# A change to a kernel

A Trainium2 kernel in raw Bass. Each change is traced through the code before it is run; then its result is given, and at the end why.

## The inputs

From the reference program:

~~~python
kernel_name = 'mk_seq_postln_d1_jaxref_r8_3568e0'
~~~

The reference program's inputs, by name, type and shape:

~~~text
L0_attn_x: float32 [2, 1024, 128]
L0_attn_Wq: float32 [128, 128]
L0_attn_bq: float32 [128]
L0_attn_Wk: float32 [128, 128]
L0_attn_bk: float32 [128]
L0_attn_Wv: float32 [128, 128]
L0_attn_bv: float32 [128]
L0_attn_Wo: float32 [128, 128]
L0_attn_bo: float32 [128]
L0_attn_Wpk: float32 [128, 128]
L0_attn_bpk: float32 [128]
L0_attn_Wpq: float32 [128, 128]
L0_attn_bpq: float32 [128]
L0_attn_rel_emb: float32 [128, 128]
L0_ffn_W1: float32 [8, 128, 256]
L0_ffn_b1: float32 [8, 256]
L0_ffn_W3: float32 [8, 128, 256]
L0_ffn_b3: float32 [8, 256]
L0_ffn_W2: float32 [8, 256, 128]
L0_ffn_b2: float32 [8, 128]
L0_ffn_Wg: float32 [128, 8]
L0_ffn_bg: float32 [8]
L0_ffn_Wf: float32 [128, 128]
L0_ffn_bf: float32 [128]
~~~

## The kernel

This version passes the check below. Parts that the changes do not touch are left out, as marked.

~~~python
import concourse.bass as bass
from concourse import mybir
from contextlib import ExitStack
F32 = mybir.dt.float32
BF16 = mybir.dt.bfloat16
F32R = mybir.dt.float32r
ALU = mybir.AluOpType
ACT = mybir.ActivationFunctionType
AX_X = mybir.AxisListType.X
B, T, D = 2, 1024, 128
H, DK = 16, 8
P = 128
NT = T // P
UNITS = B * H
# ... lines 15 to 18 left out
QH = 512
SCALE = 1.0 / 24.0 ** 0.5
LOW = -3.0e38
NE, HID = 8, 256
EPS = 1e-5
B_L, A_L, B_R, A_R, BASE_ROWS, M_ROW, T_ROWS = 48, 51, 54, 57, 60, 126, 128
# ... lines 25 to 28 left out
def head_mask(nc, pool, mask, sem, done):
    nc.gpsimd.memset(mask[:], 1.0).then_inc(sem, 1)
    pool.wait_ge(sem, done + 1)
    nc.gpsimd.affine_select(out=mask[:], in_=mask[:], compare_op=ALU.is_ge, fill=0.0, base=0,
                            pattern=[[-DK, H]], channel_multiplier=1).then_inc(sem, 1)
    pool.wait_ge(sem, done + 2)
    nc.gpsimd.affine_select(out=mask[:], in_=mask[:], compare_op=ALU.is_ge, fill=0.0, base=DK - 1,
                            pattern=[[DK, H]], channel_multiplier=-1).then_inc(sem, 1)
    pool.wait_ge(sem, done + 3)
def load_parts(sp, scratch, u, order, dst, done):
    if order is Q_ORDER:
        for r0, reps, part in ((0, 3, 0), (24, 2, 1), (40, 1, 2)):
            sp.dma_start(dst[r0:r0 + 8 * reps], bass.AP(scratch, (u * 3 + part) * DK * T,
                                                        [[0, reps], [T, DK], [1, T]])).then_inc(done, 16)
    else:
        for r0, parts in ((0, 3), (24, 2), (40, 1)):
            sides = [[0, 2]] if len(dst.shape) == 3 else []
            sp.dma_start(dst[r0:r0 + 8 * parts], bass.AP(scratch, u * 3 * DK * T,
                                                         [[T, parts * DK]] + sides + [[1, T]])).then_inc(done, 16)
def split_parts(keep):
    room = keep["probs"][:].rearrange("p n q -> p (n q)").bitcast(BF16)
    return room, [room[:, w * 3 * B * T:(w + 1) * 3 * B * T].rearrange("p (k t) -> p k t", k=3) for w in range(2)]
def store_parts(queue, scr, keep, which, b):
    parts = split_parts(keep)[1]
    for part in range(3):
        dst = bass.AP(scr[("qparts", "kparts")[which]], (b * H * 3 + part) * DK * T,
                      [[3 * DK * T, H], [T, DK], [1, T]])
        queue.dma_start(dst, parts[which][:, part, b * T:(b + 1) * T]).then_inc(keep["parts_stored"][b], 16)
def prologue(nc, a, scr, keep):
    ctx = ExitStack()
    with ctx:
        def sb(name, shape, dt=F32):
            return ctx.enter_context(nc.sbuf_tensor(name, shape, dt))
        def sem(name):
            return ctx.enter_context(nc.semaphore(name))
# ... lines 64 to 68 left out
        xT = sb("xT", [P, B * T])
# ... lines 70 to 72 left out
        qk = sb("qk", [P, 2, B * T])
        rest = sb("rest", [P, 3, T])
# ... lines 75 to 79 left out
        ends = sb("ends", [P, 2, 2 * H])
        far = sb("far", [P, T])
        farparts = room[:, 6 * B * T:6 * B * T + 3 * T].rearrange("p (k t) -> p k t", k=3)
        zrow = room[0:6, 6 * B * T + 3 * T:6 * B * T + 4 * T]
        zeros = sb("zeros", [P, S])
        hmask = sb("hmask", [P, H])
        ps = [ctx.enter_context(nc.psum_tensor(f"pp{i}", [P, QH], F32)) for i in range(8)]
        x_in, w_in, b_in, brow_in = sem("x_in"), sem("w_in"), sem("b_in"), sem("brow_in")
        masks, turned = sem("masks"), sem("turned")
        ident_ready, zero_ready = sem("ident_ready"), sem("zero_ready")
        pe_bank, copied = sem("pe_bank"), sem("copied")
        first_part, rest_done, second_part = sem("first_part"), sem("rest_done"), sem("second_part")
# ... lines 92 to 98 left out
        block = ctx.enter_context(nc.Block())
# ... lines 100 to 102 left out
        def table_rows(queue, which, order, done):
            for r, part in enumerate(order):
# ... lines 105 to 134 left out
        def _(pool):
# ... lines 136 to 163 left out
            for half, bound in ((0, HALF), (1, HALF + S)):
# ... lines 165 to 168 left out
                pool.wait_ge(masks, 10 + half)
# ... lines 170 to 177 left out
            nc.gpsimd.memset(keep["kst"][:], 1.0).then_inc(rows_set, 1)
            pool.wait_ge(rows_set, 2)
            nc.gpsimd.memset(keep["qst"][0:ONES_ROWS], 1.0).then_inc(rows_set, 1)
            pool.wait_ge(rows_set, 3)
            nc.gpsimd.memset(keep["qst"][ONES_ROWS:T_ROWS], 0.0).then_inc(rows_set, 1)
# ... lines 183 to 186 left out
            for dst in (keep["kst"][B_R:B_R + 6, :, 0, :], keep["kst"][B_L:B_L + 6, :, 1, :],
                        keep["qst"][BASE_ROWS:ONES_ROWS, :, :]):
                rows = dst.shape[0]
                pool.dma_start(dst, zrow[0:rows, :].unsqueeze(1).to_broadcast([rows, 4, T])).then_inc(keep["rows_in"], 16)
# ... lines 191 to 315 left out
        def _(v):
# ... lines 317 to 321 left out
            def rest_parts(src, rem, out, done):
                step(nc.vector.tensor_tensor(rem, src, out[0], ALU.subtract))
                step(nc.vector.tensor_copy(out[1], rem))
                nc.vector.tensor_tensor(out[2], rem, out[1], ALU.subtract).then_inc(done, 1)
            def rest_of(c):
# ... lines 327 to 329 left out
                nc.vector.tensor_tensor(rest[:, c % 3, :], chunk_src(*CHUNKS[c]), chunk_part(*CHUNKS[c], 0),
                                        ALU.subtract).then_inc(rest_done, 1)
            def third(c):
                v.wait_ge(rest_done, c + 1)
                v.wait_ge(second_part, c + 1)
                nc.vector.tensor_tensor(chunk_part(*CHUNKS[c], 2), rest[:, c % 3, :], chunk_part(*CHUNKS[c], 1),
                                        ALU.subtract).then_inc(split, 1)
# ... lines 337 to 383 left out
def gate_part(nc, step, t, b, part, done):
# ... lines 385 to 389 left out
    if part == 0:
        step(nc.vector.tensor_reduce(gmax, logit, AX_X, ALU.max))
        nc.vector.tensor_tensor(logit, logit, gmax.unsqueeze(2).to_broadcast([P, NT, NE]), ALU.subtract).then_inc(done, 1)
# ... lines 393 to 411 left out
def up_weights(keep):
    w3, w1 = (keep["raw"][i][:].rearrange("p a t s -> p (a t s)").rearrange("p (e h) -> p e h", e=NE) for i in range(2))
    flat = lambda x, r: x.rearrange(r)[:, 0:NE * HID].rearrange("p (e h) -> p e h", e=NE)
    w3_hi = flat(keep["tab"][:].rearrange("p a h s -> p (a h s)").bitcast(F32R), "p f -> p f")
    w1_hi = flat(keep["rawqk"][:].rearrange("p a t -> p (a t)").bitcast(F32R), "p f -> p f")
    w3_lo = flat(keep["skew0"][:].bitcast(F32R), "p t c -> p (t c)")
    w1_lo = flat(keep["pskew0"][:].bitcast(F32R), "p a c -> p (a c)")
    return w3, w1, w3_hi, w1_hi, w3_lo, w1_lo
def attention(nc, a, scr, keep):
    ctx = ExitStack()
    with ctx:
        def sb(name, shape, dt=F32):
            return ctx.enter_context(nc.sbuf_tensor(name, shape, dt))
        def sem(name):
            return ctx.enter_context(nc.semaphore(name))
        ident, identb, swap = keep["ident"], keep["identb"], keep["swap"]
        tab = keep["tab"]
        qst, kst = ([keep[n][:, i] for i in range(4)] for n in ("qst", "kst"))
# ... lines 430 to 440 left out
        probs = keep["probs"]
# ... lines 442 to 444 left out
        mrow = sb("mrow", [2 * NT, P], BF16)
        pvs = [sb(f"pvs{i}", [P, QH]) for i in range(2)]
# ... lines 447 to 452 stand in the diff
        misc = ctx.enter_context(nc.psum_tensor("misc", [P, QH], F32))
        misc_b = misc[:].bitcast(BF16)
        zeroed = sem("zeroed")
# ... lines 456 to 462 left out
        nat_done, near_done, far_done = sem("nat_done"), sem("near_done"), sem("far_done")
# ... lines 464 to 466 left out
        t_done, exp_done = sem("t_done"), sem("exp_done")
# ... lines 468 to 473 left out
        def natural_pieces(t):
            lo, hi = near_cols(t)
            edge = t * P + HALF
            pieces = []
            for at, c0, c1, side in ((0, lo, edge, 0), (edge - lo, edge, hi, 1), (hi - lo, 0, lo, 0), (hi, hi, T, 1)):
                while c1 > c0:
                    n = min(c1 - c0, QH - at % QH)
                    if pieces and at % QH and pieces[-1][2:] == (c0, side):
# ... lines 482 to 486 left out
        def slots():
            return range(-SLOTS_BEFORE, UNITS + SLOTS_AFTER)
        def unit(u):
            return 0 <= u < UNITS
        def rel_count(u, kind):
            return 2 * (u - 1) + kind + 1
        LAG = 5
# ... lines 494 to 499 stand in the diff
        RAW_AT = {1: 0, 2: 1, 3: 2, 4: 3}
        EARLY = SLOTS_BEFORE
        PROJ_AT = {H + 2: ("context", 0), H + 3: ("project", 0), H + 4: ("context", 1), H + 5: ("project", 1),
                   H + 9: ("tokens", 0), H + 10: ("tokens", 1), H + 11: ("gates", 0)}
        ROOT_AT, NORM_AT, LOW_AT = H + 7, H + 8, H + 12
        mv, stats, rstd = keep["mv"], keep["stats"], keep["rstd"]
        x_hi, x_lo = keep["x_hi0"], keep["x_lo0"]
        p_done, p_copied, p_read = sem("p_done"), sem("p_copied"), sem("p_read")
# ... lines 508 to 514 stand in the diff
        def wait_projected(eng, s):
            if s - 1 in PROJ_AT:
# ... lines 517 to 523 left out
        block = ctx.enter_context(nc.Block())
        @block.sync
        def _(sp):
            sp.wait_ge(keep["parts_stored"][0], 16 * 6)
            for s in slots():
# ... lines 529 to 540 left out
                if unit(u):
# ... lines 542 to 547 left out
                    for kind, dst in enumerate((qst[i][A_L:A_L + 3], qst[i][A_R:A_R + 3], kst[i][B_L:B_L + 3, 0],
                                                kst[i][B_R:B_R + 3, 1])):
                        row = ((u // H) * 4 + kind) * H + u % H
                        sp.dma_start(dst, bass.AP(scr["far"], row * 3 * T, [[T, 3], [1, T]])).then_inc(done, 16)
                u = s + 1
                if unit(u):
# ... lines 554 to 564 left out
                    if u >= 2:
                        sp.wait_ge(near_done, NT * (u - 1))
                        sp.wait_ge(nat_done, NT * (u - 1))
# ... lines 568 to 577 left out
            w3, w1 = up_weights(keep)[0:2]
            for kind in range(2):
                sp.wait_ge(skew_out[kind], 16 * UNITS)
# ... lines 581 to 590 left out
        def _(pool):
# ... lines 592 to 620 left out
            for s in slots():
# ... lines 622 to 624 left out
                if NORM_AT <= s < NORM_AT + 2:
                    g = s - NORM_AT
                    pool.wait_ge(b0_inv, 1)
                    for i in range(4 * g, 4 * g + 4):
                        nc.gpsimd.tensor_scalar(keep["xb"][:, i, :], keep["xb"][:, i, :], mv[:, i, 0:1], rstd[:, i:i + 1],
                                                ALU.subtract, ALU.mult).then_inc(b0_norm, 1)
                if LOW_AT <= s < LOW_AT + 2:
                    g = s - LOW_AT
                    tiles = slice(4 * g, 4 * g + 4)
                    pool.wait_ge(p_done, len(PROJ_AT))
                    pool.wait_ge(p_copied, 4)
                    nc.gpsimd.tensor_tensor(x_lo[:, tiles, :], keep["ctx"][:, tiles, :], x_hi[:, tiles, :], ALU.subtract)\
                        .then_inc(keep["lo0_done"], 1)
                if s == BIAS_AT:
# ... lines 639 to 641 left out
                    nc.gpsimd.tensor_tensor(x, x, keep["bf"][:].unsqueeze(1).to_broadcast([P, NT, D]), ALU.add)\
                        .then_inc(keep["x1_bf0"], 1)
                if not unit(u):
                    if unit(s):
# ... lines 646 to 657 stand in the diff
                    if kind == 1 and unit(s):
                        set_v(s)
                    if u == 0:
                        continue
# ... lines 662 to 670 left out
                    nc.gpsimd.tensor_tensor(r[:, kind], r[:, kind], fix[:], ALU.subtract).then_inc(rel_done, 1)
        @block.tensor
        def _(pe):
            def natural(u, t):
# ... lines 675 to 685 left out
                if n >= 2:
                    pe.wait_ge(near_done, n - 1)
                    pe.wait_ge(far_done, n - 1)
                o, q, k = nat[t % 2], qst[u % 4], kst[u % 4]
                pk = pskew[u % 2]
                lo, hi = near_cols(t)
# ... lines 692 to 696 left out
                c, x = t * P - lo, HALF + t // 2 * 2 * S + HALF
# ... lines 698 to 708 left out
                                            start=False, stop=True, is_transpose=True, skip_group_check=True)
                last.then_inc(nat_done, 1)
# ... lines 711 to 724 stand in the diff
                n0, n1 = max(h0, (kt - 1) * P), min(h1, (kt + 2) * P)
                for side, c0, c1 in ((1, h0, min(h1, (kt - 1) * P)), (0, max(h0, (kt + 2) * P), h1)):
# ... lines 727 to 730 left out
                if n1 > n0:
                    for qt, x0 in ((kt - 1, 2 * P), (kt, P), (kt + 1, 0)):
                        c = qt * P
                        if h0 <= c < h1 and 0 <= qt < NT:
                            last = nc.tensor.matmul(o[:, c - h0:c - h0 + P], G[:, qt, x0:x0 + P],
                                                    ident[:], start=first, stop=True,
# ... lines 737 to 742 stand in the diff
                        natural(s, t)
                    if t == MT_AT and unit(s - 1):
# ... lines 745 to 749 left out
                        elif unit(s + 1):
# ... lines 751 to 758 left out
                    if t in PV_AT:
                        lag, g = PV_AT[t]
                        u = s - lag
                        if unit(u):
                            pe.wait_ge(exp_done, 16 * u + 4 * g + 4)
# ... lines 764 to 766 left out
                                pe.wait_ge(pv_copied, u)
                            for j in range(4):
# ... lines 769 to 774 stand in the diff
                        if unit(s + 2):
                            pe.wait_ge(raw_copied, 4 * (s + 2) + 4)
                        elif unit(s - 1):
# ... lines 778 to 783 left out
                    if t in RAW_AT and unit(s + 2):
                        u, r = s + 2, RAW_AT[t]
                        kind, half = r // 2, r % 2
# ... lines 787 to 802 left out
                if s in PROJ_AT:
                    kind, g = PROJ_AT[s]
                    pe.wait_ge(fin_step, 2 * (s - 2) + 1)
                    if kind == "context":
                        pe.wait_ge(fin_done, H)
                        for i in range(4):
                            last = nc.tensor.transpose(misc[:, i * P:(i + 1) * P], keep["ctx"][:, 4 * g + i, :], ident[:])
# ... lines 810 to 812 left out
                            last = nc.tensor.matmul(misc[:, i * P:(i + 1) * P], keep["ctx"][:, 4 * g + i, :],
                                                    keep["woT"][:], start=True, stop=True)
# ... lines 815 to 822 left out
                            last = nc.tensor.matmul(misc[:, i * NE:(i + 1) * NE], keep["ctx"][:, i, :], keep["wg"][:],
                                                    start=True, stop=True)
                    last.then_inc(p_done, 1)
        @block.scalar
        def _(act):
            for s in slots():
                for t in range(NT):
                    if t == MT_AT and unit(s - 1):
# ... lines 831 to 836 left out
                        act.dma_start(qst[u % 4][M_ROW:T_ROWS, :].rearrange("r (t c) -> r t c", c=P), mrow[:])\
                            .then_inc(m_rows, 16)
                    u, tiles = t_tiles(s, t)
                    for n in tiles:
                        g = 16 * u + n
                        act.wait_ge(t_done, g + 1)
                        if g == 0:
                            for b in range(B):
                                act.wait_ge(keep["parts_stored"][b], 16 * 6)
                            act.wait_ge(keep["far_stored"], 16)
# ... lines 847 to 853 stand in the diff
                        lo, hi = near_cols(i)
                        g = near[u % 2][:, i, lo - (i - 1) * P:hi - (i - 1) * P]
                        nc.scalar.activation(g, g, ACT.Identity, bias=m_hat[:, i:i + 1]).then_inc(sub_act, 1)
                    if t == PVS_AT and unit(s - 2):
# ... lines 858 to 862 left out
                    if t in RAW_AT and unit(s + 2):
                        u, r = s + 2, RAW_AT[t]
                        kind, half = r // 2, r % 2
# ... lines 866 to 868 left out
                        bank = (misc, tps[0], tps[1], pv)[r] if u < EARLY else misc
                        nc.scalar.activation(raw[u % 2][:, kind, 4 * half:4 * half + 4, :].rearrange("p t s -> p (t s)"),
                                             bank[:], ACT.Copy).then_inc(raw_copied, 1)
# ... lines 872 to 877 stand in the diff
                    if kind == "tokens":
                        nc.scalar.activation(x_hi[:, 4 * g:4 * g + 4, :].rearrange("p t d -> p (t d)"), misc[:], ACT.Copy)
# ... lines 880 to 882 left out
        def _(v):
# ... lines 884 to 886 left out
            for kind, (mask, col) in enumerate(((keep["cmask"], S - 1), (keep["pmask"], 0))):
# ... lines 888 to 895 left out
                nc.vector.tensor_tensor(r[:, kind], r[:, kind], tmp, ALU.subtract).then_inc(rel_early, 1)
# ... lines 897 to 915 left out
                nc.vector.tensor_tensor(keep["ctx"][:, b * NT:(b + 1) * NT, h * DK:(h + 1) * DK],
                                        csum[:, :, 0:DK], crec[:].unsqueeze(2).to_broadcast([P, NT, DK]),
                                        ALU.mult).then_inc(fin_done, 1)
            for s in slots():
                for t in range(NT):
                    if unit(s):
                        u = s
                        v.wait_ge(nat_done, NT * u + t + 1)
# ... lines 924 to 929 left out
                        lo, hi = near_cols(t)
                        x0 = lo - (t - 1) * P
                        x1 = x0 + hi - lo
                        nc.vector.tensor_tensor_reduce(out=near[u % 2][:, t, x0:x1], in0=nat[t % 2][:, 0:hi - lo],
                                                       in1=skew[u % 2][:, t, x0:x1], scale=1.0, scalar=LOW,
                                                       op0=ALU.add, op1=ALU.max,
                                                       accum_out=st[:, t, 0:1]).then_inc(near_done, 1)
                        nc.vector.reduce_max(st[:, t, 1:2], nat[t % 2][:, hi - lo:T], AX_X).then_inc(far_done, 1)
# ... lines 938 to 952 left out
                    for part in GATE_AT.get((s, t), ()):
                        if part == 0:
                            v.wait_ge(p_read, p_before(UNITS, ("project", "gates")))
                        if part == 1:
                            v.wait_ge(g0_exp, 1)
                        if part == 2:
                            v.wait_ge(rel_done, rel_count(UNITS - 1, 1))
# ... lines 960 to 962 left out
                    if s == UNITS and t == 3:
                        w3, w1, w3_hi, w1_hi = up_weights(keep)[0:4]
                        v.wait_ge(keep["w_in2"], 32)
# ... lines 966 to 971 stand in the diff
                            v.wait_ge(m_hat_done, u + 1)
                        for i in SUB_AT[t]:
                            lo, hi = near_cols(i)
                            g = near[u % 2][:, i, lo - (i - 1) * P:hi - (i - 1) * P]
                            nc.vector.tensor_scalar(g, g, m_hat[:, i:i + 1], None, ALU.add).then_inc(sub_done, 1)
                if unit(s):
                    v.wait_ge(near_done, NT * (s + 1))
                    v.wait_ge(far_done, NT * (s + 1))
# ... lines 980 to 1002 left out
def ffn(nc, a, scr, keep, out):
    ctx = ExitStack()
    NTOK = B * NT
    GROUPS = NTOK // 4
    PAIRS = 3
    with ctx:
        def sb(name, shape, dt=F32):
            return ctx.enter_context(nc.sbuf_tensor(name, shape, dt))
        def sem(name):
            return ctx.enter_context(nc.semaphore(name))
        ident = keep["ident"]
        w3_hi, w1_hi, w3_lo, w1_lo = up_weights(keep)[2:6]
        x_hi, x_lo = ([keep[n + "0"], sb(n + "1", [P, NT, P], F32R)] for n in ("x_hi", "x_lo"))
# ... lines 1016 to 1026 left out
        stats, mv, rstd, logit, epsc = (keep[n] for n in ("stats", "mv", "rstd", "logit", "epsc"))
# ... lines 1028 to 1032 left out
        h3b = [sb(f"h3b{i}", [P, QH]) for i in range(2)]
        hg = [sb(f"hg{i}", [P, 2, QH]) for i in range(2)]
        hf = [sb(f"hf{i}", [P, 2, QH]) for i in range(2)]
        h_hi, h_lo = (sb(n, [P, PAIRS, 2, QH], F32R) for n in ("h_hi", "h_lo"))
        gated = [sb(f"gated{i}", [P, QH]) for i in range(2)]
        weight = keep["probs"]
        warm = sb("warm", [P, 1])
        ps = [ctx.enter_context(nc.psum_tensor(f"pf{i}", [P, QH], F32)) for i in range(8)]
        UP = 5
        DOWN, SIDE = (5, 6), 7
        w_gate, b_up = keep["w_gate"], keep["b_up"]
        w2_in = [sem(f"w2_in{i}") for i in range(2)]
        w2_hi_done, w2_lo_done = sem("w2_hi_done"), sem("w2_lo_done")
# ... lines 1046 to 1048 left out
        st_done, x_lo_rest = sem("st_done"), sem("x_lo_rest")
        x1T, x1T_c, lg, lgc = sem("x1T"), sem("x1T_c"), sem("lg"), sem("lgc")
# ... lines 1051 to 1057 stand in the diff
        od_act, od_pool, od_last, stored = (sem(n) for n in ("od_act", "od_pool", "od_last", "stored"))
        block = ctx.enter_context(nc.Block())
# ... lines 1060 to 1065 stand in the diff
            for e in (0, 1, 2, 3, 4, NE, 5, 6, 7):
                entries.append((g, e, PER_GROUP * g + (14 if e == NE else 2 * e + DOWN_LAG)))
        ENTRY = {(g, e): k for k, (g, e, _) in enumerate(entries)}
# ... lines 1069 to 1081 left out
        def reused(eng, pair):
            if pair >= PAIRS:
# ... lines 1084 to 1100 stand in the diff
            return halves[g // HALF_G][:, i:i + 4, :]
        def tile1(g, i):
            return 4 * (g - HALF_G) + i
        @block.sync
        def _(sp):
            w2v = a["L0_ffn_W2"].rearrange("e (c p) o -> p e c o", p=P)
            for i in range(2):
                part = slice(i * NE // 2, (i + 1) * NE // 2)
                sp.dma_start(w2[:, part], w2v[:, part]).then_inc(w2_in[i], 16)
            def weights(g):
                half = g % HALF_G
                if g >= HALF_G:
                    sp.wait_ge(mixed, NE * (g - HALF_G + 1))
                for e0, e1, done in ((0, 2, g_first[half]), (2, NE, g_rest[half])):
                    src = bass.AP(scr["gates"], ((g // HALF_G) * NE + e0) * NT * P + 4 * half * P,
                                  [[0, P], [NT * P, e1 - e0], [1, QH]])
                    sp.dma_start(weight[:, NE * half + e0:NE * half + e1, :], src).then_inc(done, 16)
# ... lines 1118 to 1138 left out
        def _(pool):
            def low(n):
                wait_high(pool, n)
                if n // 2 < LAST // 2:
                    pool.wait_ge(hfd, n // 2 + 1)
# ... lines 1144 to 1146 left out
                nc.gpsimd.tensor_tensor(h_lo[:, pair % PAIRS, c, :], hf[pair % 2][:, c, :], h_hi[:, pair % PAIRS, c, :],
                                        ALU.subtract).then_inc(lod, 1)
# ... lines 1149 to 1153 left out
            for m in range(LAST):
                low(m)
                if m in LOW_M:
# ... lines 1157 to 1159 left out
                    nc.gpsimd.tensor_tensor(group(x_lo, g), xT[:, i:i + 4, :], group(x_hi, g), ALU.subtract).then_inc(x_lo_rest, 1)
# ... lines 1161 to 1166 left out
            for i in range(NT, NT + 4):
                nc.gpsimd.tensor_scalar(y[:, i, :], y[:, i, :], mv[:, i, 0:1], rstd[:, i:i + 1],
                                        ALU.subtract, ALU.mult).then_inc(od_pool, 1)
        @block.tensor
        def _(pe):
# ... lines 1172 to 1181 left out
            def down_entry(k):
# ... lines 1183 to 1191 left out
                else:
# ... lines 1193 to 1195 left out
                    hi, lo = h_hi[:, pair % PAIRS], h_lo[:, pair % PAIRS]
# ... lines 1197 to 1215 left out
            pe.wait_ge(keep["w_hi_done"], 2)
            pe.wait_ge(keep["w_lo_done"], 2)
            pe.wait_ge(keep["lo0_done"], 2)
            for n, (g, e, c) in enumerate(units):
# ... lines 1220 to 1222 left out
                if n in GWT_AT:
                    b = GWT_AT[n]
# ... lines 1225 to 1228 left out
                        pe.wait_ge(lgc, 1)
                    nc.tensor.transpose(ps[SIDE][0:NT * NE, 0:P], gwx[:, b].rearrange("p e t -> p (e t)"), ident[:])\
# ... lines 1231 to 1236 stand in the diff
                        else:
                            pe.wait_ge(hgd, (j - UP) // 2 + 1)
                    o, cols = ps[j % UP], slice(c * P, (c + 1) * P)
                    nc.tensor.matmul(o[:], w_h[:, e, cols], x_h, start=True, stop=False)
                    nc.tensor.matmul(o[:], w_l[:, e, cols], x_h, start=False, stop=False)
                    nc.tensor.matmul(o[:], w_h[:, e, cols], x_l, start=False, stop=True).then_inc(up, 1)
# ... lines 1243 to 1286 left out
        def _(act):
            def flat(x):
                return x.rearrange("p t d -> p (t d)")
            def silu_high(pair):
                act.wait_ge(hgd, 2 * pair + 2)
                reused(act, pair)
                nc.scalar.activation(h_hi[:, pair % PAIRS], hg[pair % 2][:], ACT.Silu).then_inc(hid, 1)
            def silu_full(pair):
                if pair >= 2:
                    act.wait_ge(lod, 2 * (pair - 1))
                nc.scalar.activation(hf[pair % 2][:], hg[pair % 2][:], ACT.Silu).then_inc(hfd, 1)
            def silu_last(c):
                pair = LAST // 2
                act.wait_ge(hgd, 2 * pair + c + 1)
                if c == 0:
                    reused(act, pair)
                nc.scalar.activation(h_hi[:, pair % PAIRS, c, :], hg[pair % 2][:, c, :], ACT.Silu).then_inc(last_hi, 1)
# ... lines 1304 to 1310 stand in the diff
                    b = GWT_AT[n]
                    act.wait_ge(gwTd, b + 1)
                    nc.scalar.activation(gwT[b][:], ps[SIDE][0:NT * NE, 0:P], ACT.Copy).then_inc(gwTc, 1)
                act.wait_ge(up, 2 * n + 1)
                if n >= 2:
                    act.wait_ge(hgd, n - 1)
                nc.scalar.activation(h3b[n % 2][:], ps[2 * n % UP][:], ACT.Identity, bias=b3[:, e, c:c + 1])\
                    .then_inc(h3c, 1)
                if n in CONTEXT_AT:
# ... lines 1320 to 1322 left out
                    nc.scalar.activation(flat(xT[:, i:i + 4, :]), ps[SIDE][:], ACT.Copy).then_inc(ctxT_c, 1)
                if n in TOKENS_AT:
# ... lines 1325 to 1328 left out
                    nc.scalar.activation(flat(xT[:, i:i + 4, :]), ps[SIDE][:], ACT.Copy).then_inc(x1T_c, 1)
# ... lines 1330 to 1333 left out
                if n == ROOT_AT:
                    act.wait_ge(rs, 2)
                    nc.scalar.activation(rstd[:, NT:NTOK], mv[:, NT:NTOK, 1], ACT.Sqrt, bias=epsc[:]).then_inc(rt, 1)
                if n == NORM_AT:
                    act.wait_ge(rr, 1)
                if NORM_AT <= n < NORM_AT + 4:
                    for i in range(NT + 2 * (n - NORM_AT), NT + 2 * (n - NORM_AT) + 2):
                        nc.scalar.activation(x1[:, i, :], y[:, i, :], ACT.Identity, bias=nmr[:, i:i + 1],
                                             scale=rstd[:, i:i + 1]).then_inc(x1_done, 1)
                if n == GATES_AT + 2:
                    act.wait_ge(glog, 1)
                    nc.scalar.activation(gate[:, NT:NTOK, :], logit[:, NT:NTOK, :], ACT.Exp).then_inc(gexp, 1)
# ... lines 1346 to 1351 left out
            nc.scalar.activation(rstd[:, 0:i], mv[:, 0:i, 1], ACT.Sqrt, bias=epsc[:]).then_inc(rt2, 1)
            act.wait_ge(rr2, 1)
            for j in range(NT):
                nc.scalar.activation(y[:, j, :], y[:, j, :], ACT.Identity, bias=nmr[:, j:j + 1],
                                     scale=rstd[:, j:j + 1]).then_inc(od_act, 1)
            act.wait_ge(rs2, GROUPS)
            nc.scalar.activation(rstd[:, i:NTOK], mv[:, i:NTOK, 1], ACT.Sqrt, bias=epsc[:]).then_inc(rt2, 1)
        @block.vector
        def _(v):
# ... lines 1361 to 1378 left out
            def output(g, bank):
                v.wait_ge(fin, g + 1)
                if g == 0:
                    v.wait_ge(keep["x1_bf0"], 1)
# ... lines 1383 to 1386 left out
            def weigh(k):
# ... lines 1388 to 1391 left out
                half, use = g % HALF_G, g // HALF_G + 1
                v.wait_ge(g_first[half] if e < 2 else g_rest[half], 16 * use)
# ... lines 1394 to 1396 left out
                nc.vector.tensor_tensor(dst, ps[DOWN[k % 2]][:], weight[:, NE * half + e, :], ALU.mult).then_inc(mixed, 1)
# ... lines 1398 to 1414 left out
            for n, (g, e, c) in enumerate(units):
                v.wait_ge(h3c, n + 1)
                v.wait_ge(up, 2 * n + 2)
                if n >= 4:
                    v.wait_ge(hid, n // 2 - 1)
                    v.wait_ge(hfd, n // 2 - 1)
                nc.vector.scalar_tensor_tensor(out=hg[n // 2 % 2][:, c, :], in0=ps[(2 * n + 1) % UP][:], scalar=b1[:, e, c:c + 1],
                                               in1=h3b[n % 2][:], op0=ALU.add, op1=ALU.mult).then_inc(hgd, 1)
                if n < 4:
                    half = slice((n % 2) * NE // 2, (n % 2 + 1) * NE // 2)
                    if n < 2:
                        v.wait_ge(w2_in[n], 16)
                        nc.vector.tensor_copy(w2_hi[:, half], w2[:, half]).then_inc(w2_hi_done, 1)
                    else:
                        v.wait_ge(w2_hi_done, n - 1)
                        nc.vector.tensor_tensor(w2_lo[:, half], w2[:, half], w2_hi[:, half], ALU.subtract).then_inc(w2_lo_done, 1)
# ... lines 1431 to 1482 left out
            for i in range(NTOK - 4, NTOK):
                nc.vector.tensor_scalar(y[:, i, :], y[:, i, :], mv[:, i, 0:1], rstd[:, i:i + 1],
                                        ALU.subtract, ALU.mult).then_inc(od_last, 1)
# ... lines 1486 to 1489 left out
def build(nc, a, out):
    scr = {
        "qparts": nc.dram_tensor("qparts", [UNITS, 3, DK, T], BF16, kind="Internal"),
        "kparts": nc.dram_tensor("kparts", [UNITS, 3, DK, T], BF16, kind="Internal"),
        "far": nc.dram_tensor("far_rows", [P, 3, T], BF16, kind="Internal"),
        "tab": nc.dram_tensor("pos_parts", [3, P, 2 * S], BF16, kind="Internal"),
        "gates": nc.dram_tensor("gates_by_expert", [B, NT * NE, P], F32, kind="Internal"),
        "ring": nc.dram_tensor("skew_ring", [2, 2, NT * P, 2 * S], F32, kind="Internal"),
    }
    ctx = ExitStack()
    with ctx:
        keep = {}
        for name, shape, dt in (("ident", [P, P], F32), ("swap", [P, P], F32), ("identb", [P, P], BF16), ("cmask", [P, S], F32),
                                ("pmask", [P, S], F32), ("woT", [P, P], F32), ("bo_row", [P, D], F32),
                                ("xb", [P, B * NT, D], F32),
                                ("v", [P, B * NT, D], F32),
                                ("ctx", [P, B * NT, D], F32)):
            keep[name] = ctx.enter_context(nc.sbuf_tensor(name, shape, dt))
        keep["probs"] = ctx.enter_context(nc.sbuf_tensor("probs", [P, 16, QH], F32))
        keep["tab"] = ctx.enter_context(nc.sbuf_tensor("tab", [P, 2, H, S], BF16))
        keep["rawqk"] = ctx.enter_context(nc.sbuf_tensor("rawqk", [P, 4, T], BF16))
        keep["raw"] = [ctx.enter_context(nc.sbuf_tensor(f"raw{i}", [P, 2, NT, S], F32)) for i in range(2)]
        keep["skew0"] = ctx.enter_context(nc.sbuf_tensor("skew0", [P, NT, NEAR], F32))
        keep["pskew0"] = ctx.enter_context(nc.sbuf_tensor("pskew0", [P, 2, 2 * (HALF + NT // 2 * S)], F32))
        for name, shape in (("b1", [P, NE, 2]), ("b3", [P, NE, 2]), ("wg", [P, NE]), ("bg", [P, NE])):
            keep[name] = ctx.enter_context(nc.sbuf_tensor(name, shape, F32))
        NTOK = B * NT
        for name, shape in (("stats", [P, NTOK, 6]), ("mv", [P, NTOK, 2]), ("rstd", [P, NTOK]), ("epsc", [P, 1]),
# ... lines 1518 to 1520 left out
            keep[name] = ctx.enter_context(nc.sbuf_tensor(name, shape, F32))
# ... lines 1522 to 1528 stand in the diff
            keep["qst"] = stacks.enter_context(nc.sbuf_tensor("qst", [T_ROWS, 4, T], BF16))
            keep["kst"] = stacks.enter_context(nc.sbuf_tensor("kst", [T_ROWS, 4, 2, T], BF16))
            for n, name in enumerate(("rawq", "rawk")):
                keep[name] = [keep["rawqk"][:, 2 * n + i, :] for i in range(2)]
            keep["parts_stored"] = [stacks.enter_context(nc.semaphore(f"parts_stored{b}")) for b in range(B)]
            keep["far_stored"] = stacks.enter_context(nc.semaphore("far_stored"))
            keep["rows_in"] = stacks.enter_context(nc.semaphore("rows_in"))
            keep["raw_in"] = [stacks.enter_context(nc.semaphore(f"raw_in{i}")) for i in range(2)]
# ... lines 1537 to 1552 left out
~~~

## The check

Each version is built for the chip and then run in the instruction-level simulator with its race detector on. The run must end, and the outputs must be finite and agree with the reference within bounds. A version can fail by a data race, a semaphore race, a deadlock, NaN or inf, wrong values, a read of memory that it has not written, or a refusal by the build. The simulator fills memory that was never written with NaN and refuses most reads of bytes that still belong to an earlier tile.

## Change 1, to the kernel above

~~~diff
--- before.py
+++ after.py
@@ -447,6 +447,7 @@
         m_hat = sb("m_hat", [P, NT])
         csum = sb("csum", [P, NT, DK + 1])
         crec = sb("crec", [P, NT])
+        warm = sb("warm_silu", [P, 1])
         nat = [ctx.enter_context(nc.psum_tensor(f"nat{i}", [P, T], F32)) for i in range(2)]
         tps = [ctx.enter_context(nc.psum_tensor(f"tps{i}", [P, QH], F32)) for i in range(2)]
         pv = ctx.enter_context(nc.psum_tensor("pv", [P, QH], F32))
@@ -494,6 +495,13 @@
         def t_tiles(s, t):
             u, i = (s - 1, t - LAG) if t >= LAG else (s - 2, t + NT - LAG)
             return (u, (2 * i, 2 * i + 1)) if unit(u) else (u, ())
+        DRAIN = 16 * (UNITS - 2) + 2 * (NT - LAG)
+        UP_AT = {4: 0, 5: 1}
+        def score_bank(g):
+            if g < DRAIN or (g - DRAIN) % 4 < 2:
+                return tps[g % 2][:]
+            c = (g - DRAIN) % 4 - 2
+            return nat[1][:, c * QH:(c + 1) * QH]
         PV_AT = {7: (1, 0), 1: (2, 1), 3: (2, 2), 5: (2, 3)}
         PVS_AT, FIN_AT = 5, 6
         MT_AT = 1
@@ -508,7 +516,7 @@
         xb0_done, b0_stat, b0_var, b0_inv, b0_norm = (
             sem(n) for n in ("xb0_done", "b0_stat", "b0_var", "b0_inv", "b0_norm"))
         b0_step, later_set, g0_logit, g0_exp = (sem(n) for n in ("b0_step", "later_set", "g0_logit", "g0_exp"))
-        GATE_AT = {(H + 12, 6): (0,), (H + 14, 4): (1,), (UNITS, 4): (2, 3), (UNITS, 5): (4, 5), (UNITS, 7): (6, 7)}
+        GATE_AT = {(H + 12, 6): (0,), (H + 14, 4): (1,), (UNITS, 6): (2, 3), (UNITS, 7): (4, 5), (UNITS + 1, 2): (6, 7)}
         GATE_EXP, BIAS_AT = (H + 13, 2), H + 14
         def p_before(s, kinds):
             return sum(1 for k in PROJ_AT if k < s and PROJ_AT[k][0] in kinds)
@@ -646,12 +654,6 @@
                         set_v(s)
                     if s == UNITS:
                         add_bias(1, xb_done)
-                        w3, w1, w3_hi, w1_hi, w3_lo, w1_lo = up_weights(keep)
-                        pool.wait_ge(near_done, NT * (UNITS - 1))
-                        pool.wait_ge(nat_done, NT * (UNITS - 1))
-                        for n, (w, hi, lo) in enumerate(((w3, w3_hi, w3_lo), (w1, w1_hi, w1_lo))):
-                            pool.wait_ge(keep["w_hi_done"], n + 1)
-                            nc.gpsimd.tensor_tensor(lo, w, hi, ALU.subtract).then_inc(keep["w_lo_done"], 1)
                     continue
                 r = raw[u % 2]
                 for kind in range(2):
@@ -711,14 +713,19 @@
             def transposed(u, n):
                 kt, half = n // 2, n % 2
                 g = 16 * u + n
-                if g >= 2:
+                if g >= DRAIN + 4:
+                    pe.wait_ge(exp_done, g - 3)
+                elif g >= DRAIN + 2:
+                    pe.wait_ge(near_done, NT * UNITS)
+                    pe.wait_ge(far_done, NT * UNITS)
+                elif g >= 2:
                     pe.wait_ge(exp_done, g - 1)
                 elif g == 0:
                     pe.wait_ge(raw_copied, 4 * EARLY)
                 pe.wait_ge(sub_done, ON_DVE * u + min(ON_DVE, kt + 2))
                 if kt + 2 > ON_DVE:
                     pe.wait_ge(sub_act, (NT - ON_DVE) * u + min(NT, kt + 2) - ON_DVE)
-                o, q, k = tps[n % 2], qst[u % 4], kst[u % 4]
+                o, q, k = score_bank(g), qst[u % 4], kst[u % 4]
                 G = near[u % 2]
                 h0, h1 = half * QH, (half + 1) * QH
                 first, last = True, None
@@ -737,6 +744,22 @@
                                                     is_transpose=True, skip_group_check=True)
                             first = False
                 last.then_inc(t_done, 1)
+            w3_hi, w1_hi, w3_lo, w1_lo = up_weights(keep)[2:6]
+            def up_products(n):
+                if n == 0:
+                    pe.wait_ge(near_done, NT * UNITS)
+                    pe.wait_ge(far_done, NT * UNITS)
+                    pe.wait_ge(keep["lo0_done"], 2)
+                    pe.wait_ge(keep["w_hi_done"], 2)
+                    pe.wait_ge(keep["w_lo_done"], 2)
+                else:
+                    pe.wait_ge(exp_done, 16 * UNITS)
+                x_h, x_l = x_hi[:, 0:4, :], x_lo[:, 0:4, :]
+                for half, w_h, w_l in ((0, w3_hi, w3_lo), (1, w1_hi, w1_lo)):
+                    o, cols = nat[n][:, half * QH:(half + 1) * QH], slice(n * P, (n + 1) * P)
+                    nc.tensor.matmul(o, w_h[:, 0, cols], x_h, start=True, stop=False)
+                    nc.tensor.matmul(o, w_l[:, 0, cols], x_h, start=False, stop=False)
+                    nc.tensor.matmul(o, w_h[:, 0, cols], x_l, start=False, stop=True).then_inc(keep["up"], 1)
             for s in slots():
                 for t in range(NT):
                     if unit(s):
@@ -769,6 +792,8 @@
                                 last = nc.tensor.matmul(pv[32 * j:32 * j + 32, :], vst[u % 2][:, 2 * g + j // 2, :],
                                                         probs[:, 4 * g + j, :], start=g == 0, stop=g == 3)
                             last.then_inc(pv_done, 1)
+                    if s == UNITS + 1 and t in UP_AT:
+                        up_products(UP_AT[t])
                     if t == FIN_AT and unit(s - 2):
                         u = s - 2
                         pe.wait_ge(pv_copied, u + 1)
@@ -847,7 +872,7 @@
                             act.wait_ge(keep["rows_in"], 16 * 3)
                         if u >= 1:
                             act.wait_ge(pv_done, 4 * (u - 1) + n // 4 + 1)
-                        nc.scalar.activation(probs[:, n, :], tps[n % 2][:], ACT.Exp, scale=SCALE).then_inc(exp_done, 1)
+                        nc.scalar.activation(probs[:, n, :], score_bank(g), ACT.Exp, scale=SCALE).then_inc(exp_done, 1)
                     if t in SUB_ACT and unit(s - 1):
                         u, i = s - 1, SUB_ACT[t]
                         act.wait_ge(m_hat_done, u + 1)
@@ -872,6 +897,8 @@
                     if (s, t) == GATE_EXP:
                         act.wait_ge(g0_logit, 1)
                         nc.scalar.activation(keep["gate"][:, 0:NT, :], keep["logit"][:, 0:NT, :], ACT.Exp).then_inc(g0_exp, 1)
+                    if s == UNITS + 1 and t == PVS_AT:
+                        nc.scalar.activation(warm[:], keep["epsc"][:], ACT.Silu)
                 if s in PROJ_AT and PROJ_AT[s][0] in ("context", "tokens"):
                     kind, g = PROJ_AT[s]
                     act.wait_ge(p_done, p_before(s, ("context", "project", "tokens")) + 1)
@@ -966,6 +993,11 @@
                         v.wait_ge(raw_done, 4 * UNITS)
                         for hi, w in ((w3_hi, w3), (w1_hi, w1)):
                             nc.vector.tensor_copy(hi, w).then_inc(keep["w_hi_done"], 1)
+                    if s == UNITS and t in (4, 5):
+                        w, hi, lo = up_weights(keep)[t - 4::2]
+                        v.wait_ge(nat_done, NT * (UNITS - 1))
+                        v.wait_ge(keep["w_hi_done"], t - 3)
+                        nc.vector.tensor_tensor(lo, w, hi, ALU.subtract).then_inc(keep["w_lo_done"], 1)
                     if t in SUB_AT and unit(s - 1):
                         u = s - 1
                         if t == 0:
@@ -1051,7 +1083,8 @@
         glog, gexp, gwd, gwTd, gwTc, bd = (sem(n) for n in ("glog", "gexp", "gwd", "gwTd", "gwTc", "bd"))
         g_out = sem("g_out")
         g_first, g_rest = ([sem(f"{n}{i}") for i in range(2)] for n in ("g_first", "g_rest"))
-        up, h3c, hgd, hfd = (sem(n) for n in ("up", "h3c", "hgd", "hfd"))
+        up = keep["up"]
+        h3c, hgd, hfd = (sem(n) for n in ("h3c", "hgd", "hfd"))
         hid, lod, last_hi, last_f, lo_last = (sem(n) for n in ("hid", "lod", "last_hi", "last_f", "lo_last"))
         down, mixed, added = sem("down"), sem("mixed"), sem("added")
         fin, fy, rs2, rt2, rr2 = (sem(n) for n in ("fin", "fy", "rs2", "rt2", "rr2"))
@@ -1060,6 +1093,7 @@
         units = [(g, e, c) for g in range(GROUPS) for e in range(NE) for c in range(2)]
         PER_GROUP = 2 * NE
         LAST = len(units) - 1
+        DONE_BEFORE = 2
         DOWN_LAG = 5
         entries = []
         for g in range(GROUPS):
@@ -1084,17 +1118,17 @@
                 g, e, _ = units[2 * (pair - PAIRS)]
                 eng.wait_ge(down, ENTRY[g, e] + 1)
         HALF_G = GROUPS // B
-        GWT_AT = {0: 0, 30: 1}
+        GWT_AT = {0: 0, 32: 1}
         CONTEXT_AT = {1: 2, 2: 3}
         PROJECT_AT = {3: 2, 5: 3}
         RESIDUAL_AT = {4: 2, 6: 3}
         STATS_AT, MEANS_AT = {5: 2, 7: 3}, {6: 2, 8: 3}
         ROOT_AT, NORM_AT = 9, 11
         TOKENS_AT = {14: 2, 17: 3}
-        LOW_M, BIAS_M = {11: 2, 14: 3}, 16
+        LOW_M, BIAS_M = {11: 2, 14: 3}, 40
         GATES_AT = 19
         GATE_PARTS = {20: 0, 22: 1, 23: 2, 24: 3, 25: 4, 26: 5, 27: 6, 28: 7}
-        FINAL_AT = {32: 0, 40: 1, 55: 2}
+        FINAL_AT = {33: 0, 40: 1, 55: 2}
         OUT_AT, OUT_STATS_AT, OUT_MEANS_AT = ({n + i: g for n, g in FINAL_AT.items()} for i in (1, 2, 3))
         def group(halves, g):
             i = 4 * (g % HALF_G)
@@ -1231,6 +1265,8 @@
                         .then_inc(gwTd, 1)
                 x_h, x_l = group(x_hi, g), group(x_lo, g)
                 for j, w_h, w_l in ((2 * n, w3_hi, w3_lo), (2 * n + 1, w1_hi, w1_lo)):
+                    if n < DONE_BEFORE:
+                        continue
                     if j >= UP:
                         if (j - UP) % 2 == 0:
                             pe.wait_ge(h3c, (j - UP) // 2 + 1)
@@ -1304,7 +1340,6 @@
                 if c == 0:
                     act.wait_ge(lod, 2 * (pair - 1))
                 nc.scalar.activation(hf[pair % 2][:, c, :], hg[pair % 2][:, c, :], ACT.Silu).then_inc(last_f, 1)
-            nc.scalar.activation(warm[:], epsc[:], ACT.Silu)
             act.wait_ge(b_up, 32)
             for n, (g, e, c) in enumerate(units):
                 if n in GWT_AT:
@@ -1522,7 +1557,7 @@
         for name in ("x_hi0", "x_lo0"):
             keep[name] = ctx.enter_context(nc.sbuf_tensor(name, [P, NT, P], F32R))
         for name in ("w_in2", "w_gate", "b_up", "w_hi_done", "w_lo_done", "lo0_done", "gw0_done", "bf_in", "wf_in", "b2_in",
-                     "x1_bf0"):
+                     "x1_bf0", "up"):
             keep[name] = ctx.enter_context(nc.semaphore(name))
         stacks = ExitStack()
         with stacks:
~~~

### Trace

Step 1. Hunks in order.
- `warm_silu` [P,1] is added in attention SBUF.
- `DRAIN`, `UP_AT` and `score_bank` put some scores in `nat[1]`.
- `GATE_AT` shifts parts 2-7 later on Vector.
- Pool loses the `w_lo` subtractions with waits near_done, nat_done, w_hi_done.
- `transposed` gets new waits and bank.
- PE gains `up_products`, called in slot UNITS+1 at t=4 and 5.
- The Exp reads `score_bank(g)`.
- ACT gains the Silu warm-up at slot 33, t=5.
- Vector gains `w_lo` at slot 32, t=4 and 5.
- `up` becomes `keep["up"]`; ffn skips matmuls for n<2; its own warm-up goes.
- `GWT_AT`, `BIAS_M` and `FINAL_AT` constants move.

Step 2. Drain numbering. UNITS=32, so DRAIN = 16*30+2*3 = 486. `t_tiles` gives unit 30 tiles n=0..5 in slot 31 (t=5..7) and n=6..15 in slot 32 (t=0..4); unit 31 takes n=0..5 in slot 32 and n=6..15 in slot 33 (t=0..4). So g=486 is the first tile of slot 32, after the last `natural` call in slot 31. Banks: 486, 487 to tps0, tps1; 488, 489 to the halves of nat[1]; 490, 491 to tps; and so on; 508, 509 to nat[1]; 510, 511 to tps. Parity agrees, as 486 is even. PE and ACT call the same function with the same g.

Step 3. Are the bank reuses guarded? g=486 waits `exp_done, 485`, so tile 484 has been read from tps0. g=488 and 489 wait for near_done and far_done at 256, Vector's last reads of nat[1]. g=490 waits for 487, meaning tile 486 is read; g=492 waits for 489, meaning 488; g=511 waits for 508, meaning 507. All reuse distances are four. Each nat half is 512 fp32, exactly one 2 KiB bank, so ACT on one half and PE on the other are in different banks. `near_done` reaches 256 at Vector's slot 31, t=7, which needs PE's slot 31 naturals and nothing later from PE. No cycle there.

Step 4. `up_products(0)` in slot 33, t=4 writes nat[0], last read by Vector at unit 31, t=6; the 256 waits close it. `up_products(1)` overwrites nat[1], where tiles 508 and 509 lay; `exp_done, 512` covers them. Could that wait hang? PE issues tiles 510 and 511 by slot 33, t=4. ACT's Exp for unit 31, n=15 needs `pv_done` 4*30+4=124, issued by PE in slot 32, t=5. Both precede up_products(1), so the wait is met.

Step 5. Operands. `up_weights(keep)[2:6]` is w3_hi, w1_hi, w3_lo, w1_lo, matching the names. `x_hi[:, 0:4, :]` is group 0 of ffn's `group(x_hi, 0)`. ffn units 0 and 1 are (0,0,0) and (0,0,1), so expert 0 and columns 0:128 and 128:256, as `slice(n * P, ...)`. The operand forms are the ffn's own: F32R weights and activations, 512 fp32 outputs in one bank. PE waits for lo0_done 2, w_hi_done 2, w_lo_done 2, the same three as ffn. lo0_done comes from slots 28 and 29 on Pool.

Step 6. Does the ffn find the results where it looks? Attention's PSUM sequence is nat0 (2 banks), nat1 (2), tps (2), pv, misc: 8 banks. ffn allocates pf0..7 in order. Products n=0 are in banks 0, 1 and n=1 in banks 2, 3; ffn reads `ps[2n%5]` and `ps[(2n+1)%5]`: 0, 1, 2, 3. `up` stands at 4 on entry; ACT waits 1 and 3, Vector waits 2 and 4; n=2 adds numbers 5 and 6. The skipped trips have j<UP and carried no reuse wait. The first reuse, j=5 at n=2, waits h3c 1, as before.

Step 7. Moved `w_lo`. t=4: `[0::2]` gives w3, w3_hi, w3_lo; t=5: `[1::2]` gives w1, w1_hi, w1_lo. w_hi_done waits are 1 and 2, so the same-engine read of hi has its semaphore. w arrives by w_in2 at 32, waited at t=3. w3_lo lies on skew0, last read by Vector for unit 30; Vector waited near_done 256 at the end of slot 31. w1_lo lies on pskew0, last read by PE for unit 30; nat_done 248 closes it. The removed Pool near_done wait is therefore replaced. Both tensor inputs start at partition 0. PE's up_products(0) depends on Vector's slot 32, which depends on nothing in up_products.

Step 8. Gate parts. Part 2 retains the wait `rel_count(UNITS - 1, 1)` and the order 2..7 is unchanged, still ending within attention at slot 33, t=2. Part bodies and their scratch are left out. The printed consumer, GWT at ffn n=0, is later.

Step 9. Silu warm-up. epsc is a kept tensor; its writer is left out, though attention is past its root stage by then. The Silu follows the last Exp. The output has no increment, and its bytes may serve an ffn tensor; the Block boundary lies between. What the boundary does is not printed, and no fault follows from it. Growth is 4 bytes of data per partition.

Step 10. ffn constants. GWT for b=1 goes from n=30 to 32; gate part 7 ends at n=28. Weights for group 2 are first needed near entry (2,0), n=37, and rest on the copy ACT makes at the head of n=32; this waits only on PE's n=32, so no cycle appears. Is SIDE safe, with FINAL now at n=33, one trip after? If the final product uses SIDE, the waits of the two up products alone do not suffice: at n=33, j=66 waits hgd 31 and j=67 waits h3c 32, which is ACT's n=31. A further wait that covers ACT's copy, such as one on gwTc, would be needed, and the final's PE lines are left out. GWT at n=0 followed by CONTEXT at n=1, both on SIDE, has the same one-trip spacing, so such spacing must be explicitly guarded there. The printed lines do not show a failure for FINAL.

Step 11. BIAS_M from 16 to 40: Pool adds to the second half later. Group 2's output is at n=55; `x1_bf0` shows an explicit wait for group 0, and the second-half wait is left out. Pool's adds from m=40 on need hidden pairs and down entries of trips before 55, and nothing of trip 55 or later, so DVE at n=55 can wait on them without a cycle.

Step 12. Weighing: the riskiest new access is the PE overwrite of nat[1] after scores sat there, closed by `pe.wait_ge(exp_done, 16 * UNITS)`, with `exp_done, g - 3` for the ring. Residual doubt is the SIDE bank between n=32 and 33 and the late bias, both in unprinted lines. The forecast is a pass.

Verdict before the run: it passes the check (chance of passing: 77 in 100).

### Result

The version read memory that it had not written, or went out of bounds.

~~~text
RuntimeError: Attempt to read data for psum tensor pf0 (id: 15) accessed memory that's potentially conflicting with
  - nat0 (line 451, 
~~~

## Trying a fix

The message, cut after "line 451,", refuses a read through `pf0` (id 15) because its bytes conflict with `nat0`; line 451 of the changed file allocates `nat`. `up_products(0)` writes units 0's two products through `nat[0]`, and `up_products(1)` fills `nat[1]`. `attention` then releases both, and `ffn` allocates `pf0` to `pf7` afresh. With `n < DONE_BEFORE` skipped, nothing writes `pf0` to `pf3` before ACT and Vector read them. Step 6 matched bank addresses, but equal addresses do not carry ownership between tensors. The `continue` exposes this. One repair is to keep the same tensors alive through `ffn`. Allocating them in `build` before `prologue` would collide with its eight banks, so `attention` enters them on `build`'s stack, and `ffn` takes four views and allocates four banks.

~~~diff
--- before.py
+++ after.py
@@ -449,5 +449,6 @@
         crec = sb("crec", [P, NT])
         warm = sb("warm_silu", [P, 1])
-        nat = [ctx.enter_context(nc.psum_tensor(f"nat{i}", [P, T], F32)) for i in range(2)]
+        nat = [keep["hold"].enter_context(nc.psum_tensor(f"nat{i}", [P, T], F32)) for i in range(2)]
+        keep["nat"] = nat
         tps = [ctx.enter_context(nc.psum_tensor(f"tps{i}", [P, QH], F32)) for i in range(2)]
         pv = ctx.enter_context(nc.psum_tensor("pv", [P, QH], F32))
@@ -1070,5 +1071,6 @@
         weight = keep["probs"]
         warm = sb("warm", [P, 1])
-        ps = [ctx.enter_context(nc.psum_tensor(f"pf{i}", [P, QH], F32)) for i in range(8)]
+        ps = [keep["nat"][i // 2][:, i % 2 * QH:(i % 2 + 1) * QH] for i in range(4)]
+        ps += [ctx.enter_context(nc.psum_tensor(f"pf{i}", [P, QH], F32)) for i in range(4, 8)]
         UP = 5
         DOWN, SIDE = (5, 6), 7
@@ -1534,5 +1536,5 @@
     ctx = ExitStack()
     with ctx:
-        keep = {}
+        keep = {"hold": ctx}
         for name, shape, dt in (("ident", [P, P], F32), ("swap", [P, P], F32), ("identb", [P, P], BF16), ("cmask", [P, S], F32),
                                 ("pmask", [P, S], F32), ("woT", [P, P], F32), ("bo_row", [P, D], F32),
~~~

All four early products are now written and read through `nat0` and `nat1`, so no ownership changes between them. PSUM still totals eight banks: four held, then `tps`, `pv` and `misc`, later `pf4` to `pf7`. The new risks are that `nat` outlives SBUF tensors entered before it, which needs separate release of the two memories, and that left-out lines may use `ps` differently. A hidden fault on `SIDE` is possible; a pass is still the likelier outcome. Chance of passing: 77 in 100.

The patched version passed the check.

The run bears out the ownership fault and its cure; it was not run on a chip. The early products, the skipped matmuls and the waits stay; the price is that `nat0` and `nat1` stay allocated until `build`'s `ctx` closes. That `prologue` ends before `attention` allocates rests on left-out lines, though the pass agrees with it. No run tested the moved constants alone.

## Why change 1 failed

The deciding rule is in the text of the check: most reads of bytes that still belong to an earlier tensor are refused through a new one; for these a write through the new one has to come first. Before the change, ffn's own matmuls wrote its first four banks, ahead of the reads that wait on `up`.

A chip has no tensor names. If those four banks lie at the bytes of `nat`, it would read the products, ordered by `up`; only the checker objects. In that case the patch leaves the chip the same work at the same bytes and only quiets the check; what it adds is that the sharing is written in the code and no longer rests on where the allocator places `pf0` to `pf3`.

The trace in hindsight. Step 6 went wrong. It says "ffn allocates pf0..7 in order. Products n=0 are in banks 0, 1 and n=1 in banks 2, 3; ffn reads" and took equal addresses to be enough. It did not ask who writes each `ps` tensor under its own name before its first read, although the check's text was at hand.

Step 12 named the overwrite of `nat[1]` as the riskiest access. The crossing from attention's tensors to ffn's was riskier.

The recounted numbers of steps 2 to 4 hold: `DRAIN` is 486, the reuse distance is four tiles from tile 490 on (it is two for tiles 486 and 487, so the "All" of step 3 is too wide, without harm), and the last Exp needs `pv_done` at 124. The doubts in steps 10 and 11 named no fault, and the patched version passed with those constants in place. Step 11 dates group 2's output at 55, which is its key in `FINAL_AT`; `OUT_AT` adds one, so it stands at 56, without harm.

To carry over. When a change moves a producer into an earlier allocation scope and leaves the consumer in a later one, check that both use one allocation that is still live. Matching banks and a carried semaphore do not satisfy this checker.
